# Macaron block: expert layers around linear attention and a quantised feed-forward

A Trainium2 kernel in raw Bass, and a series of changes to it. Each change is traced through the code, then its result is given.

The kernel runs an expert layer, linear attention, a quantised feed-forward and a second expert layer on 2048 tokens, held as 16 tiles of 128 in four groups. Each engine has its own instruction stream, and counted semaphores order the streams across shared SBUF tensors and eight PSUM banks. For each expert layer the tensor engine ranks tokens and sums expert counts by matmuls, and the vector engine turns the sums into positions and a list of 23 tile codes. In the second expert layer the first `SURE` = 5 codes are made early, from the first three groups, through small columns of `bank[7]` and the table `first_lists`. The scalar and tensor engines read that table into registers after `codes_ready` and `list_ready`, so that work on these tiles starts before the last group is routed.

## The inputs

The reference program's inputs, by name, type and shape:

~~~text
L0_attn_x: float32 [4, 512, 128]
L0_attn_ln1_g: float32 [128]
L0_attn_ln1_b: float32 [128]
L0_attn_wq: float32 [128, 128]
L0_attn_wk: float32 [128, 128]
L0_attn_wv: float32 [128, 128]
L0_attn_wo: float32 [128, 128]
L0_attn_ln2_g: float32 [128]
L0_attn_ln2_b: float32 [128]
L0_attn_w1: float32 [128, 512]
L0_attn_w2: float32 [512, 128]
L0_ffn_router_W: float32 [128, 8]
L0_ffn_router_b: float32 [8]
L0_ffn_W1: float32 [8, 128, 512]
L0_ffn_b1: float32 [8, 512]
L0_ffn_W2: float32 [8, 512, 128]
L0_ffn_b2: float32 [8, 128]
~~~

## The kernel

This version passes the check below. Parts that the changes do not touch are left out, as marked.

~~~python
import numpy as np
import concourse.bass as bass
from concourse import mybir
from contextlib import ExitStack
P = 128
D = 128
B = 4
S = 512
TOK = B * S
T = TOK // P
GT = S // P
NG = T // GT
NE = 8
F = 512
FC = F // P
H = 16
DH = D // H
LEVELS = 256
HALF = LEVELS // 2
NT = (TOK + NE * (P - 1)) // P
NV = NG * NE
TPE = TOK // P
TPE_BITS = TPE.bit_length() - 1
UPTO = [(S * (g + 1) + NE * (P - 1)) // P for g in range(NG)]
BACK = {18: (0, 1), 19: (2, 3), 21: (4, 5), 22: (6, 7)}
PICKED = 2 * GT
PARTS = 2
NV1 = PARTS * NE
SURE = (TOK - S - NE * (P - 1) + P - 1) // P
CODES = NE * TPE + 1
ALIGNED = 32
MEAN_AT, RSTD_AT, TOK_AT, LG_AT = D, D + 1, D + 2, D + 4
PW = LG_AT + NE
FILL = CODES * P * PW // P
UNROLL = 8
RING = 4
FIRST = 3
LEAD = 4
AHEAD = UNROLL + 2
UNPACED, STEP, PACED_BACK = 5, 1.53, 2
DEEP = 4
FILL_AT, FILL_PARTS = 10, 4
ROWS_BY_ACT = 4
ROWS_BY_POOL = 3
POOL_ROWS = 2
W2_BY_ACT = 3
H1_BY_POOL = 2
WARM_START, WARM_FRONT, WARM_ROUTE, WARM_GATHER, WARM_STEP, WARM_TAIL = 14, 6, 16, 14, 6, 10
EPS = 1e-5
MAGIC = 1.5 * 2.0 ** 23
W1_AT, B1_AT, B2_AT, W2_AT, EW = 0, F, F + FC, F + FC + D, F + FC + D + FC * D
CW = W2_AT
def bc(ap, shape):
    return ap.broadcast_to(list(shape))
def macaron_kernel(nc, x_d, g1_d, b1_d, wq_d, wk_d, wv_d, wo_d, g2_d, b2_d, w1_d, w2_d,
                   rw_d, rb_d, ew1_d, eb1_d, ew2_d, eb2_d, out_d):
    f32, bf16, f16 = mybir.dt.float32, mybir.dt.bfloat16, mybir.dt.float16
    i16, i32, u32 = mybir.dt.int16, mybir.dt.int32, mybir.dt.uint32
    ALU, ACT, AX = mybir.AluOpType, mybir.ActivationFunctionType, mybir.AxisListType.X
    x_v = x_d.rearrange("b (p j) d -> p b j d", j=GT)
    xn_scr = nc.dram_tensor("xn_scratch", [TOK, D], f32, kind="Internal").ap()
    xn_scr_v = xn_scr.rearrange("(b p j) d -> p b j d", b=NG, j=GT)
    slot_scr = nc.dram_tensor("slot_scratch", [NT * P, D], f32, kind="Internal").ap()
    slot_scr_v = slot_scr.rearrange("(k p) d -> p k d", p=P)
    row_scr = nc.dram_tensor("row_scratch", [CODES * P, PW], f32, kind="Internal").ap()
# ... lines 66 to 69 left out
    with ctx:
        def sb(name, shape, dt=f32):
            return ctx.enter_context(nc.sbuf_tensor(name, shape, dt))
        def sem(name):
            return ctx.enter_context(nc.semaphore(name))
# ... lines 75 to 105 left out
        rowid = sb("rowid", [P, P], f16)
        tileid = sb("tileid", [P, NT])
        token1 = sb("token1", [P, T])
        mhalf = sb("mhalf", [P, GT, 2])
        sel_end = sb("sel_end", [NV, NG, NE])
        sel_gap = sb("sel_gap", [NV, NG, NE])
        sel_step = sb("sel_step", [NV, NG, NE])
        add_step = sb("add_step", [NV, 2])
        whole = sb("whole", [1, NV])
        whole1 = sb("whole1", [1, NV1])
        ecapb = sb("ecapb", [P, GT, NE], bf16)
        ones_v = sb("ones_v", [NV, P])
        xnT = sb("xnT", [D, T, P])
        lg = sb("lg", [P, T, NE])
# ... lines 120 to 125 left out
        gate = sb("gate", [P, T])
        eid = sb("eid", [P, NT], i32)
        codei = sb("codei", [P, NT], i32)
        v3 = sb("v3", [P, T, NE])
        pos = sb("pos", [P, T])
# ... lines 131 to 141 left out
        off_row = sb("off_row", [P, ROWS_BY_ACT, P], f16)
        minus_token1 = sb("minus_token1", [P, T])
        srcu = sb("srcu", [P, NT], u32)
        Xg = sb("Xg", [P, UNROLL, D])
        ewc_own = sb("ewc_own", [P, UNROLL, CW])
        xT = sb("xT", [D, RING, P])
        hT = sb("hT", [P, RING, F])
        ysb = sb("ysb", [P, NT, D])
        Yg = xnT
        pay = sb("pay", [P, T, PW])
        ohsum = sb("ohsum", [P, NE], bf16)
        posu1 = sb("posu1", [P, T], u32)
        tcol1 = sb("tcol1", [NV1, 1])
        inv1 = sb("inv1", [NV1, NT])
        lists = sb("lists", [P, 2, ALIGNED], i32)
        first_lists = sb("first_lists", [NE, 2, ALIGNED], i32)
        hits_a = sb("hits_a", [P, 1])
        tcol_a = sb("tcol_a", [NE, 1])
        step_a = sb("step_a", [NE, 1])
        inv_a = sb("inv_a", [NE, SURE])
        ex1 = sb("ex1", [P, UNROLL, NE])
        sum1 = sb("sum1", [P, NT])
        gate1 = sb("gate1", [P, NT])
        h1 = sb("h1", [P, 2, GT, D])
        h1T = sb("h1T", [D, 2, S])
        eqrq = sb("eqrq", [D, 2, 2, S])
        eq, rq = eqrq[:, 0, :, :], eqrq[:, 1, :, :]
        Xp = eqrq[:, :, :, :].rearrange("p a b s -> p (a b s)")[:, 0:UNROLL * PW].rearrange("p (u w) -> p u w", w=PW)
        phiq = sb("phiq", [D, 2, S])
        ek = sb("ek", [P, 2, GT, D])
        rk = sb("rk", [P, 2, GT, D])
# ... lines 173 to 182 left out
        bank = [ctx.enter_context(nc.psum_tensor(f"bank{i}", [P, 512], f32)) for i in range(8)]
# ... lines 184 to 295 left out
        PICKS = [[(0, 2), (2, 2)], [(g, 1) for g in range(NG)]]
        def picks(m, g=NG - 1):
            return m * len(PICKS[0]) + 1 + [first + n > g for first, n in PICKS[m]].index(True)
        LN = [(kind, b) for kind in ("m0", "l", "m1") for b in range(B)]
        LN_AT = {k: i + 1 for i, k in enumerate(LN)}
        def uses(ahead):
            return len(range(ahead, NT, UNROLL))
        class Tile:
            def __init__(self, k):
                self.k, self.parity, self.slot = k, k % 2, k % RING
                self.ahead, self.round = k % UNROLL, k // UNROLL
        def load_list(eng, table, most):
            return nc.values_load_multi_w_load_instructions(
                table, [eng.engine], min_val=0, max_val=most,
                skip_runtime_bounds_check_because="the engine that makes the table clamps all of it to this range")[1]
        def within(value, most):
            return nc.s_assert_within(value, min_val=0, max_val=most, skip_runtime_bounds_check_because=
                                      "codes are clamped to 0 to 128, and 128 is taken as 127")
        def expert_of(code):
            return within(within(code - (code >> (TPE_BITS + 3)), NE * TPE - 1) >> TPE_BITS, NE - 1)
        def load_rows(eng, t, code):
            eng.dma_start(Xp[:, t.ahead, :], row_scr_v[bass.ds(code, 1), :, :].squeeze(0)).then_inc(xp_in[t.ahead], 16)
        def group_of(k):
            return [k < n for n in UPTO].index(True)
        def tiles_of(g):
            return UPTO[g] - (UPTO[g - 1] if g else 0)
        def load_w2(eng, experts):
            for e in experts:
                eng.dma_start(ew[:, e, W2_AT:EW].rearrange("p (c d) -> p c d", d=D),
                              ew2_d[e, :, :].rearrange("(c p) d -> p c d", p=P)).then_inc(w2_in, 16)
        def x3_count(b, j):
            return b + 1 if b < B - 2 else B - 1 + (b - (B - 2)) * GT + j
        def up_bank(k, c):
            return bank[6] if k + 1 == NT and c >= FC // 2 else bank[(2, 3, 7)[k % 3]]
        def ups_before_down(m, k):
            first = k + 2 if m == 0 and k > DEEP else k + 1
            return range(first, min(NT, k + (3 if m == 0 and k >= DEEP else 2)))
        def xn_bank(m, g):
            return 0 if m else g % 2
        def hidden_bank(c):
            return bank[(2, 3, 4, 1)[c]]
        def row_bank(b, j):
            if b + 2 < B:
                return bank[6 + b % 2]
            return bank[((6, 7, 2, 4), (7, 6, 1, 3))[b - (B - 2)][j]]
        def logits_bank(m, g):
            return 5 if m or g < 2 else 6
        block = ctx.enter_context(nc.Block(no_gpsimd_drain=True))
        @block.sync
        def _(sp):
# ... lines 346 to 356 left out
            def load_weights(t, e):
                sp.dma_start(ewc[t.ahead], ew[:, bass.ds(e, 1), 0:CW].squeeze(1)).then_inc(ewc_in[t.ahead], 16)
            def store_slots(k):
                sp.dma_start(slot_scr_v[:, k, :], ysb[:, k, :]).then_inc(y_stored[group_of(k)], 16)
            sp.wait_ge(whole_ready, 1)
            codes = load_list(sp, codei[0:1, 0:NT], NE * TPE - 1)
            sp.wait_ge(ew_in, 16 * 2)
            sp.wait_ge(ebias_ready, 1)
# ... lines 365 to 381 left out
            for at in range(0, FILL, T * D):
                n = min(T * D, FILL - at)
                sp.dma_start(row_fill_v[:, at:at + n], xn[:, :, :].rearrange("p t d -> p (t d)")[:, 0:n]).then_inc(fill_done, 16)
            sp.wait_ge(list_ready, 1)
# ... lines 386 to 407 left out
        def _(pool):
            chain = [0]
            def link(ins):
                chain[0] += 1
                ins.then_inc(pool_chain, 1)
                pool.wait_ge(pool_chain, chain[0])
# ... lines 414 to 419 left out
            g.memset(avg[:, :], 1.0 / D).then_inc(pool_chain, 1)
            g.memset(sel_end[:, :, :], 1.0).then_inc(pool_chain, 1)
            g.memset(sel_gap[:, :, :], 1.0).then_inc(pool_chain, 1)
            g.memset(sel_step[:, :, :], 0.0).then_inc(pool_chain, 1)
            g.memset(add_step[:, 0:1], 0.0).then_inc(pool_chain, 1)
            g.memset(add_step[:, 1:2], float(TPE)).then_inc(pool_chain, 1)
            g.memset(ones_v[:, :], 1.0).then_inc(pool_chain, 1)
            g.memset(whole[:, :], (P - 1.0) / P - 0.498046875).then_inc(pool_chain, 1)
            g.memset(whole1[:, NE:NV1], -0.498046875).then_inc(pool_chain, 1)
            g.memset(whole1[:, 0:NE], (P - 1.0) / P - 0.498046875).then_inc(pool_chain, 1)
            chain[0] += 15
            g.memset(mhalf[:, :, :], -0.5).then_inc(const_ready, 1)
# ... lines 432 to 438 left out
            def where(t, op, base, pattern, p, fill):
                return g.affine_select(out=t, in_=t, compare_op=op, fill=fill, base=base, pattern=pattern,
                                       channel_multiplier=p)
# ... lines 442 to 462 left out
            def normaliser(at):
# ... lines 464 to 473 left out
                if kind == "l":
                    g.tensor_scalar(nmean[:, a, :, :], mv[:, ts, 0:1], -1.0, None, ALU.mult).then_inc(pool_chain, 1)
                    chain[0] += 1
                    pool.wait_ge(pool_chain, chain[0])
# ... lines 478 to 539 left out
            def bring_back(group, j):
# ... lines 541 to 545 left out
                elif group + 1 < NG:
                    pool.wait_ge(y_ready, min(NT - 1, UPTO[group] + 1 + j))
                g.indirect_dma_start(out=Yg[:, t, :], out_offset=None, in_=slot_scr[0:UPTO[group] * P, :],
                                     in_offset=bass.IndirectOffsetOnAxis(ap=posu[:, t:t + 1], axis=0)
# ... lines 550 to 574 left out
            def scatter_rows(b, part=range(GT)):
                pool.wait_ge(pos_ready, b + 1)
                for j in part:
                    t = b * GT + j
                    g.indirect_dma_start(out=row_scr, out_offset=bass.IndirectOffsetOnAxis(ap=posu1[:, t:t + 1], axis=0),
                                         in_=pay[:, t, :], in_offset=None).then_inc(scattered[b], 16)
            def store_rows():
                for k in range(NT):
# ... lines 583 to 592 left out
            pool.wait_ge(w_in, 16 * 8)
            g.tensor_scalar(gb[:, 2:4], gb[:, 2:4], 10.0, None, ALU.mult).then_inc(gb_ready, 1)
            first_rows(2)
            g.tensor_scalar(ew[:, :, B1_AT:W2_AT], ew[:, :, B1_AT:W2_AT], 0.5, None, ALU.mult).then_inc(b2_halved, 1)
            first_rows(3)
            normaliser(LN_AT["l", 0] - 1)
# ... lines 599 to 616 left out
        def _(act):
            A = nc.scalar.activation
            def take_xn(m, g):
                act.wait_ge(xnT_ps, m * NG + g + 1)
                A(xnT[:, g * GT:(g + 1) * GT, :], bank[xn_bank(m, g)][:, :], ACT.Copy).then_inc(xnT_ready, 1)
# ... lines 622 to 626 left out
            def exponentials():
                act.wait_ge(lg_ready, picks(0))
                A(ex[:, :, :], lg[:, :, :], ACT.Exp).then_inc(ex_ready, 1)
            def chances(k):
                t = Tile(k)
                act.wait_ge(xp_in[t.ahead], 16 * (1 + t.round))
                A(ex1[:, t.ahead, :], Xp[:, t.ahead, LG_AT:PW], ACT.Exp).then_inc(ex1_ready, 1)
# ... lines 634 to 707 left out
            def norm1(b):
                act.wait_ge(h1T_ps, b + 1)
                A(h1T[:, b % 2, :], bank[0][:, :], ACT.Identity, scale=gb[:, 0:1], bias=gb[:, 1:2]
                  ).then_inc(h1T_ready, 1)
# ... lines 712 to 716 left out
            def take_kv(b):
# ... lines 718 to 722 left out
                A(vx[:, s, :, 0:D], bank[4][:, :].rearrange("p (t d) -> p t d", d=D), ACT.Copy).then_inc(v_out, 1)
            def take_q(b, attention=None):
                s = b % 2
                act.wait_ge(q_ps, b + 1)
                A(eq[:, s, :], bank[2][:, :], ACT.Exp)
                if attention is not None:
                    take_att(attention)
                A(rq[:, s, :], bank[2][:, :], ACT.Relu).then_inc(q_out, 1)
# ... lines 731 to 741 left out
            def lookup(b, chunks=range(FC)):
                for c in chunks:
                    act.wait_ge(level_ready, b * FC + c + 1)
                    A(actT[:, b % 2, c, :], level[:, c, :], ACT.Gelu_apprx_tanh, scale=0.1).then_inc(act_ready, 1)
            def take_att(b):
                act.wait_ge(attT_ps, b + 1)
                A(attT[:, b % 2, :], bank[1][:, :], ACT.Copy).then_inc(attT_ready, 1)
# ... lines 749 to 790 left out
            act.wait_ge(codes_ready, 1)
            codes = load_list(act, first_lists[0:1, 0, 0:SURE], CODES - 1)
            for g in range(NG - 1):
                act.wait_ge(scattered[g], 16 * GT)
            for k in range(SURE):
                load_rows(act, Tile(k), codes[k])
            experts(1)
        @block.tensor
        def _(pe):
            mm = nc.tensor.matmul
            def keep_warm(n):
                for _ in range(n):
                    mm(bank[2][:, :], ones_bf[:, :], bc(ones_bf[:, :].unsqueeze(1), [P, 4, P]), start=True, stop=True)
            pe.wait_ge(const_ready, 2)
            keep_warm(5)
            def turn_xn(m, g):
                if m == 0:
                    pe.wait_ge(x_in[g], 16)
                else:
                    pe.wait_ge(h2T_ready, B)
                if g >= 2 - m:
                    pe.wait_ge(xnT_ready, m * NG + g - 1 + m)
                for j in range(GT):
                    t = g * GT + j
                    if m == 1:
                        pe.wait_ge(x3_ready, x3_count(g, j))
                    last = nc.tensor.transpose(bank[xn_bank(m, g)][:, j * P:(j + 1) * P],
                                               pay[:, t, 0:D] if m else x[:, t, :], ident[:, :])
                last.then_inc(xnT_ps, 1)
            def turn_last(j):
                pe.wait_ge(x3_ready, x3_count(B - 1, j))
                if j == 0:
                    pe.wait_ge(xnT_ready, 2 * NG - 1)
                turned = nc.tensor.transpose(bank[0 if j < 2 else 4][:, j * P:(j + 1) * P],
                                             pay[:, T - GT + j, 0:D], ident[:, :])
                if j % 2 == 1:
                    turned.then_inc(xnT_ps, 1)
            def logits_last(n):
                pe.wait_ge(xnT_ready, 2 * NG + n)
                if n == 0:
                    pe.wait_ge(pos_ready, NG - 1)
                for j in range(2 * n, 2 * n + 2):
                    last = mm(bank[5][:, j * NE:(j + 1) * NE], xnT[:, T - GT + j, :], rwc[:, :], start=True, stop=True)
                if n == 1:
                    last.then_inc(logits_ps, 1)
# ... lines 836 to 844 left out
            def ranks():
                R = bank[3]
                pe.wait_ge(oh_ready, picks(0, 0))
                pe.wait_ge(const_ready, 10)
                mm(bank[5][0:NV, 0:1], whole[:, :], ones_v[0:1, 0:1], start=True, stop=False, skip_group_check=True)
                mm(bank[5][0:NV, 2:4], ident[0:NV, 0:NV], add_step[:, :], start=False, stop=False, skip_group_check=True)
                def spread(t):
                    return mm(R[:, (t + 1) * NE:T * NE], ones_bf[:, :], bc(oh[:, t, :].unsqueeze(1), [P, T - 1 - t, NE]),
                              start=False, stop=t == T - 2, skip_group_check=True)
                mm(R[:, 0:T * NE], ones_bf[0:1, :], bc(ecapb[0:1, 0, :].unsqueeze(1), [1, T, NE]),
                   start=True, stop=False, skip_group_check=True)
                mm(R[:, 0:PICKED * NE], before[:, :], oh[:, 0:PICKED, :], start=False, stop=False, skip_group_check=True)
                for t in range(PICKED):
                    spread(t)
                keep_warm(1)
                pe.wait_ge(oh_ready, picks(0))
                mm(bank[4][:, 4:5], oh[:, :, :].rearrange("p t e -> p (t e)"), ones_bf[:, 0:1], start=True, stop=True
                   ).then_inc(hits_ps, 1)
                mm(bank[6][:, 0:NT], ones_v[0:1, :], tileid[0:1, :], start=True, stop=False, skip_group_check=True)
                mm(R[:, PICKED * NE:T * NE], before[:, :], oh[:, PICKED:T, :], start=False, stop=False,
                   skip_group_check=True)
                spread(PICKED)
                spread(PICKED + 1)
                pe.wait_ge(sums_ready, 1)
                pe.wait_ge(hits_ready, 1)
                mm(bank[5][0:NV, 0:1], sums[:, :, :].rearrange("p g e -> p (g e)"), hits[:, :], start=False, stop=True,
                   skip_group_check=True).then_inc(counts_ps, 1)
                for t in range(PICKED + 2, T - 1):
                    last = spread(t)
                last.then_inc(rank_ps, 1)
            def tile_list():
                pe.wait_ge(tcol_ready, 1)
                mm(bank[5][0:NV, 2:3], sel_end[:, :, :].rearrange("v g e -> v (g e)"), tcol[:, :],
                   start=False, stop=True, skip_group_check=True)
                mm(bank[5][0:NV, 3:4], sel_step[:, :, :].rearrange("v g e -> v (g e)"), tcol[:, :],
                   start=False, stop=True, skip_group_check=True).then_inc(steps_ps, 1)
                keep_warm(1)
                pe.wait_ge(inv_ready, 1)
                mm(bank[6][:, 0:NT], ones_v[0:NV - 1, :], inv[0:NV - 1, :], start=False, stop=True,
                   skip_group_check=True).then_inc(code_ps, 1)
            def ranks1(b):
                ts = slice(b * GT, (b + 1) * GT)
                R = bank[5][:, GT * NE:2 * GT * NE]
                if b == NG - 1:
                    mm(bank[4][0:NV1, 0:1], whole1[:, :], ones_v[0:1, 0:1], start=True, stop=False, skip_group_check=True)
                    mm(bank[4][0:NV1, 2:4], ident[0:NV1, 0:NV1], add_step[0:NV1, :], start=False, stop=False,
                       skip_group_check=True)
                    mm(bank[6][:, 0:NT], ones_v[0:1, :], tileid[0:1, :], start=True, stop=False, skip_group_check=True)
                pe.wait_ge(oh_ready, picks(1, b))
                if b == 0:
                    pe.wait_ge(pay_ready, 2)
                if b == NG - 2:
                    mm(bank[7][0:(b + 1) * GT * NE, 0:1], oh[:, 0:(b + 1) * GT, :].rearrange("p t e -> p (t e)"),
                       ones_bf[:, 0:1], start=True, stop=True, skip_group_check=True).then_inc(hits_ps, 1)
                if b == NG - 1:
                    mm(bank[6][:, NT:NT + 1], oh[:, :, :].rearrange("p t e -> p (t e)"), ones_bf[:, 0:1],
                       start=False, stop=True, skip_group_check=True).then_inc(hits_ps, 1)
                mm(R, ones_bf[0:1, :], ecapb[0:1, :, :], start=True, stop=False, skip_group_check=True)
                mm(R, before[:, :], oh[:, ts, :], start=False, stop=False, skip_group_check=True)
                if b >= 1:
                    pe.wait_ge(ohsum_ready, b)
                    mm(R, ones_bf[:, :], bc(ohsum[:, :].unsqueeze(1), [P, GT, NE]), start=False, stop=False,
                       skip_group_check=True)
                for j in range(GT - 1):
                    last = mm(R[:, (j + 1) * NE:GT * NE], ones_bf[:, :],
                              bc(oh[:, b * GT + j, :].unsqueeze(1), [P, GT - 1 - j, NE]),
                              start=False, stop=j == GT - 2, skip_group_check=True)
                last.then_inc(rank1_ps, 1)
            def first_counts():
                rows = (NG - 1) * GT * NE
                pe.wait_ge(hits_ready, 2)
                mm(bank[7][0:NE, 2:3], whole1[:, NE:NV1], ones_v[0:1, 0:1], start=False, stop=False, skip_group_check=True)
                mm(bank[7][0:NE, 8:8 + SURE], ones_v[0:1, 0:NE], tileid[0:1, 0:SURE], start=False, stop=False,
                   skip_group_check=True)
                mm(bank[7][0:NE, 2:3], sums[0:rows, 1, :], hits_a[0:rows, :], start=False, stop=True, skip_group_check=True
                   ).then_inc(counts_ps, 1)
            def first_ends():
                pe.wait_ge(tcol_ready, 2)
                mm(bank[7][0:NE, 4:5], sel_end[0:NE, NG - 1, :], tcol_a[:, :], start=False, stop=True, skip_group_check=True
                   ).then_inc(steps_ps, 1)
            def first_codes():
                pe.wait_ge(inv_ready, 2)
                mm(bank[7][0:NE, 8:8 + SURE], ones_v[0:NE, 0:NE], inv_a[:, :], start=False, stop=True, skip_group_check=True
                   ).then_inc(code_ps, 1)
            def tile_list1():
                first = NG - PARTS
                pe.wait_ge(hits_ready, 3)
                mm(bank[4][0:NV1, 0:1], sums[:, 0:PARTS, :].rearrange("p g e -> p (g e)"), hits[:, :],
                   start=False, stop=True, skip_group_check=True).then_inc(counts_ps, 1)
                keep_warm(2)
                pe.wait_ge(tcol_ready, 3)
                mm(bank[4][0:NV1, 2:3], sel_end[0:NV1, first:NG, :].rearrange("v g e -> v (g e)"), tcol1[:, :],
                   start=False, stop=True, skip_group_check=True)
                mm(bank[4][0:NV1, 3:4], sel_step[0:NV1, first:NG, :].rearrange("v g e -> v (g e)"), tcol1[:, :],
                   start=False, stop=True, skip_group_check=True).then_inc(steps_ps, 1)
                keep_warm(2)
                pe.wait_ge(inv_ready, 3)
                mm(bank[6][:, 0:NT], ones_v[0:NV1 - 1, :], inv1[0:NV1 - 1, :], start=False, stop=True,
                   skip_group_check=True).then_inc(code_ps, 1)
            def sources():
                pe.wait_ge(inq_ready, 1)
# ... lines 946 to 960 left out
            def experts(m, e):
# ... lines 962 to 990 left out
                turn(0)
                keep_warm(2 if m else 1)
                up(0)
                turn(1)
# ... lines 995 to 1006 left out
            for g in range(NG):
                if g + 2 < NG:
                    turn_xn(0, g + 2)
                if g < 2:
                    keep_warm(1)
                logits(0, g)
                if g == 1:
# ... lines 1014 to 1016 left out
            tile_list()
            keep_warm(5)
            pe.wait_ge(eid_ready, 1)
            e = load_list(pe, eid[0:1, 0:NT], NE - 1)
            sources()
            keep_warm(11)
            experts(0, e)
            pe.wait_ge(w_in, 16 * 8)
            keep_warm(2)
            def turn1(b):
                if b == 1:
# ... lines 1028 to 1087 left out
            def up2(b, chunks=range(FC)):
                pe.wait_ge(h2T_ready, b + 1)
                if b == 0 and chunks[0] == 0:
                    pe.wait_ge(ffw_in, 16 * 2)
                for c in chunks:
                    n = b * FC + c
                    if b >= 1:
                        pe.wait_ge(level_ready, n - FC + 1)
                    mm(hidden_bank(c)[:, :], w1[:, c * P:(c + 1) * P], h1T[:, b % 2, :], start=True, stop=True
                       ).then_inc(u_ps, 1)
            def down2(b):
                if b >= 2:
                    pe.wait_ge(x3_ready, x3_count(B - 2, GT - 1) if b + 1 == B else x3_count(b - 2, GT - 1))
                pe.wait_ge(act_ready, (b + 1) * FC)
                for j in range(GT):
                    if j == 1 and b >= 1:
                        logits(1, b - 1)
                    if j == GT - 1 and b >= 1:
                        ranks1(b - 1)
                        if b + 1 == B:
                            turn_last(0)
                            turn_last(1)
                            first_counts()
                    if b + 2 == B and j >= 2:
                        pe.wait_ge(level_ready, (B - 1) * FC + (1, 3)[j - 2])
                    for c in range(FC):
                        last = mm(row_bank(b, j)[:, j * P:(j + 1) * P], actT[:, b % 2, c, j * P:(j + 1) * P],
                                  w2[:, c, :], start=c == 0, stop=c == FC - 1)
                    if j + 1 == GT or b + 2 >= B:
                        last.then_inc(w2_ps, 1)
            for b in range(B):
                keys_values(b)
                queries(b)
                if b == 0:
                    turn1(1)
                    sum_kv(b)
                else:
                    turn_att(b - 1)
# ... lines 1126 to 1131 left out
                numerators(b)
            up2(0, range(3))
            turn_att(B - 1)
            turn2(1)
            project(B - 1)
            up2(0, range(3, FC))
            up2(1)
            turn2(2)
            down2(0)
            turn2(3)
            for b in range(1, B):
                if b + 1 < B:
                    up2(b + 1)
                turn_xn(1, b - 1)
                down2(b)
            first_ends()
            turn_last(2)
            logits_last(0)
            first_codes()
            turn_last(3)
            keep_warm(3)
            logits_last(1)
            keep_warm(2)
            pe.wait_ge(list_ready, 1)
            e = load_list(pe, first_lists[0:1, 1, 0:SURE], NE - 1)
            keep_warm(4)
            ranks1(NG - 1)
            tile_list1()
            keep_warm(3)
            pe.wait_ge(list_ready, 2)
            e = e + load_list(pe, lists[0:1, 1, 0:NT - SURE], NE - 1)
            experts(1, e)
        @block.vector
        def _(dve):
            chain = [0]
            v = nc.vector
            def link(ins):
                chain[0] += 1
                ins.then_inc(dve_chain, 1)
                dve.wait_ge(dve_chain, chain[0])
# ... lines 1172 to 1183 left out
            def pick(m, g, n=1):
                ts, nt = slice(g * GT, (g + n) * GT), n * GT
                lg_at = pay[:, ts, LG_AT:PW] if m else lg[:, ts, :]
                scale = pay[:, ts, RSTD_AT:RSTD_AT + 1] if m else rstd[:, ts, 0:1]
                dve.wait_ge(logits_ps, m * NG + g + n)
                dve.wait_ge(rstd_ready, LN_AT[f"m{m}", g + n - 1])
                link(v.tensor_tensor(out=lg_at,
                                     in0=bank[logits_bank(m, g)][:, 0:nt * NE].rearrange("p (t e) -> p t e", e=NE),
                                     in1=bc(scale, [P, nt, NE]), op=ALU.mult))
                link(v.tensor_tensor(out=lg_at, in0=lg_at,
                                     in1=bc(rb[:, :].unsqueeze(1), [P, nt, NE]), op=ALU.add))
                link(v.tensor_reduce(lmax[:, ts], lg_at, AX, ALU.max))
                v.tensor_tensor(out=lg_at, in0=lg_at, in1=bc(lmax[:, ts].unsqueeze(2), [P, nt, NE]),
                                op=ALU.subtract).then_inc(lg_ready, 1)
                dve.wait_ge(lg_ready, picks(m, g))
                if m == 0 and g == 0:
                    dve.wait_ge(const_ready, 3)
                link(v.scalar_tensor_tensor(out=key[:, ts, :], in0=lg_at, scalar=0.0,
                                            in1=bc(prefer[:, :].unsqueeze(1), [P, nt, NE]),
                                            op0=ALU.is_ge, op1=ALU.mult))
                link(v.tensor_reduce(kmax[:, ts], key[:, ts, :], AX, ALU.max))
                v.tensor_tensor(out=oh[:, ts, :], in0=key[:, ts, :], in1=bc(kmax[:, ts].unsqueeze(2), [P, nt, NE]),
                                op=ALU.is_equal).then_inc(oh_ready, 1)
            def gates():
                dve.wait_ge(ex_ready, 1)
                link(v.tensor_reduce(psum_e[:, :], ex[:, :, :], AX, ALU.add))
                link(v.reciprocal(gate[:, :], psum_e[:, :]))
                link(v.tensor_scalar(gate[:, :], gate[:, :], 0.5, None, ALU.mult))
            def row_hits(tiles):
                for t in tiles:
# ... lines 1214 to 1220 left out
            def list_sources():
                dve.wait_ge(src_ps, 1)
                v.tensor_scalar(srcu[:, :], bank[4][:, 0:NT], 1.0, 0.0, ALU.subtract, ALU.max).then_inc(src_ready, 1)
            def route():
# ... lines 1225 to 1231 left out
                R = bank[3]
# ... lines 1233 to 1235 left out
                dve.wait_ge(steps_ps, 1)
                v.tensor_scalar(inv[:, :], tileid[0:NV, :], bank[5][0:NV, 2:3], bank[5][0:NV, 3:4], ALU.is_ge, ALU.mult
                                ).then_inc(inv_ready, 1)
                dve.wait_ge(dve_chain, pos_done)
# ... lines 1240 to 1246 left out
                dve.wait_ge(code_ps, 1)
                v.tensor_scalar(codei[:, :], bank[6][:, 0:NT], NE * TPE - 1.0, None, ALU.min).then_inc(whole_ready, 1)
                dve.wait_ge(whole_ready, 1)
                v.tensor_scalar(eid[:, :], codei[:, :], TPE_BITS, None, ALU.arith_shift_right).then_inc(eid_ready, 1)
                v.tensor_tensor(out=inq[:, :, :], in0=bc(bank[6][:, 0:NT].unsqueeze(1), [P, T, NT]),
                                in1=bc(qf[:, :].unsqueeze(2), [P, T, NT]), op=ALU.is_equal).then_inc(inq_ready, 1)
                row_hits(range(2, T - ROWS_BY_ACT - ROWS_BY_POOL))
                list_sources()
                link(v.tensor_tensor(out=kq[:, :, :], in0=inq[:, :, :], in1=bc(tileid[:, :].unsqueeze(1), [P, T, NT]),
                                     op=ALU.mult))
                link(v.tensor_reduce(ktok[:, :], kq[:, :, :], AX, ALU.add))
# ... lines 1258 to 1260 left out
            def place(b):
                ts = slice(b * GT, (b + 1) * GT)
                R = bank[5][:, GT * NE:2 * GT * NE].rearrange("p (t e) -> p t e", e=NE)
                dve.wait_ge(rank1_ps, b + 1)
                link(v.tensor_tensor(out=v3[:, ts, :], in0=R, in1=oh[:, ts, :], op=ALU.mult))
                with nc.allow_low_precision(reason="a sum of one whole number below 2 to the 14 and zeros"):
                    v.tensor_reduce(posu1[:, ts], v3[:, ts, :], AX, ALU.add).then_inc(pos_ready, 1)
                if b + 1 < NG:
                    with nc.allow_low_precision(reason="sums of up to 16 ones"):
                        v.tensor_reduce(ohsum[:, :], oh[:, 0:(b + 1) * GT, :].rearrange("p t e -> p e t"), AX, ALU.add
                                        ).then_inc(ohsum_ready, 1)
            def take_hits():
                dve.wait_ge(hits_ps, 3)
                v.tensor_copy(hits[:, :], bank[6][:, NT:NT + 1]).then_inc(hits_ready, 1)
            def first_hits():
                rows = (NG - 1) * GT * NE
                dve.wait_ge(hits_ps, 2)
                v.tensor_copy(hits_a[0:rows, :], bank[7][0:rows, 0:1]).then_inc(hits_ready, 1)
            def first_tiles():
                dve.wait_ge(counts_ps, 2)
                v.tensor_scalar(tcol_a[:, :], bank[7][0:NE, 2:3], MAGIC, MAGIC, ALU.add, ALU.subtract).then_inc(tcol_ready, 1)
                dve.wait_ge(tcol_ready, 2)
                return later(v.tensor_scalar(step_a[:, :], tcol_a[:, :], -1.0, float(TPE), ALU.mult, ALU.add))
            def first_steps(step_done):
                dve.wait_ge(dve_chain, step_done)
                dve.wait_ge(steps_ps, 2)
                v.tensor_scalar(inv_a[:, :], tileid[0:NE, 0:SURE], bank[7][0:NE, 4:5], step_a[:, 0:1], ALU.is_ge, ALU.mult
                                ).then_inc(inv_ready, 1)
            def first_list():
                dve.wait_ge(code_ps, 2)
                v.tensor_scalar(first_lists[0:NE, 0, 0:SURE], bank[7][0:NE, 8:8 + SURE], NE * TPE - 1.0, None, ALU.min
                                ).then_inc(codes_ready, 1)
                dve.wait_ge(codes_ready, 1)
                v.tensor_scalar(first_lists[0:NE, 1, 0:SURE], first_lists[0:NE, 0, 0:SURE], TPE_BITS, None, ALU.arith_shift_right
                                ).then_inc(list_ready, 1)
            def variances(b):
                ts = slice(b * GT, (b + 1) * GT)
                v.tensor_scalar(avar[:, ts, 0:1], pay[:, ts, RSTD_AT:RSTD_AT + 1], 1.0, EPS, ALU.mult, ALU.add
                                ).then_inc(a_var, 1)
            def deviations(b):
                ts = slice(b * GT, (b + 1) * GT)
                dve.wait_ge(a_guess, B + 1 + b - (B - 2))
                link(v.scalar_tensor_tensor(out=astep[:, :, 0:1], in0=aguess[:, ts, 0:1], scalar=-0.5, in1=aguess[:, ts, 0:1],
                                            op0=ALU.mult, op1=ALU.mult))
                link(v.tensor_tensor(out=astep[:, :, 0:1], in0=astep[:, :, 0:1], in1=avar[:, ts, 0:1], op=ALU.mult))
                v.scalar_tensor_tensor(out=pay[:, ts, RSTD_AT:RSTD_AT + 1], in0=astep[:, :, 0:1], scalar=1.5,
                                       in1=aguess[:, ts, 0:1], op0=ALU.add, op1=ALU.mult).then_inc(rstd_ready, 1)
            def list_tiles():
                dve.wait_ge(counts_ps, 3)
                v.tensor_scalar(tcol1[:, :], bank[4][0:NV1, 0:1], MAGIC, MAGIC, ALU.add, ALU.subtract).then_inc(tcol_ready, 1)
                dve.wait_ge(steps_ps, 3)
                v.tensor_scalar(inv1[:, :], tileid[0:NV1, :], bank[4][0:NV1, 2:3], bank[4][0:NV1, 3:4], ALU.is_ge, ALU.mult
                                ).then_inc(inv_ready, 1)
                dve.wait_ge(code_ps, 3)
                link(v.tensor_scalar(codei[:, :], bank[6][:, 0:NT], NE * TPE - 1.0, None, ALU.min))
                v.tensor_scalar(lists[:, 1, 0:NT - SURE], codei[:, SURE:NT], TPE_BITS, None, ALU.arith_shift_right
                                ).then_inc(list_ready, 1)
                v.tensor_scalar(lists[:, 0, 0:NT], bank[6][:, 0:NT], CODES - 1.0, None, ALU.min).then_inc(codes_ready, 1)
            def experts(m):
                def take_x(k):
# ... lines 1321 to 1417 left out
            def begin0(g):
                dve.wait_ge(x_in[g], 16)
                statistics("m0", g, x)
# ... lines 1421 to 1424 left out
            link(last)
            v.tensor_scalar(sums[:, :, :], sums[:, :, :], 1.0 / P, None, ALU.mult).then_inc(sums_ready, 1)
            begin0(0)
            begin0(1)
# ... lines 1429 to 1444 left out
            def phi(dst, e, r, done):
                v.scalar_tensor_tensor(out=dst, in0=e, scalar=1.0, in1=r, op0=ALU.min, op1=ALU.add).then_inc(done, 1)
            def second_batch_rows():
                dve.wait_ge(a_ready, 2)
# ... lines 1449 to 1460 left out
            def mask_kv(b):
# ... lines 1462 to 1465 left out
                v.tensor_tensor(out=KVm[:, s, 0:D], in0=bank[5][:, 0:D], in1=bmask[:, :, :].rearrange("p h e -> p (h e)"),
                                op=ALU.mult)
                v.tensor_scalar(KVm[:, s, D:D + H], hmask[:, :], bank[5][:, D:D + 1], None, ALU.mult
                                ).then_inc(KVm_ready, 1)
            def divide(b):
# ... lines 1471 to 1473 left out
                for j in range(2):
                    last = v.tensor_scalar(den[:, s, 2 * j:2 * j + 2, :], nd[j][:, :, D:D + H], 1e-6, None, ALU.add)
                link(last)
                link(v.reciprocal(rden[:, s, :, :], den[:, s, :, :]))
# ... lines 1478 to 1490 left out
            def begin2(b):
                dve.wait_ge(x2_ready, b + 1)
                statistics("l", b, xi)
            def quantise(b, chunks=range(FC)):
                for c in chunks:
                    n = b * FC + c
                    dve.wait_ge(u_ps, n + 1)
                    if b >= 1:
                        dve.wait_ge(act_ready, n - FC + 1)
                    v.tensor_scalar(level[:, c, :], hidden_bank(c)[:, :], -float(HALF), HALF - 1.0, ALU.max, ALU.min
                                    ).then_inc(level_ready, 1)
            finish_rstd(1)
# ... lines 1503 to 1535 left out
            for b in range(B - 2):
# ... lines 1537 to 1546 left out
                statistics("m1", b, pay[:, :, 0:D], pay[:, :, MEAN_AT:RSTD_AT + 1])
            def row_tile(b, j):
                t = b * GT + j
                dve.wait_ge(w2_ps, x3_count(b, j))
                v.tensor_tensor(out=pay[:, t, 0:D], in0=row_bank(b, j)[:, j * P:(j + 1) * P], in1=xi[:, t, :], op=ALU.add
                                ).then_inc(x3_ready, 1)
                dve.wait_ge(x3_ready, x3_count(b, j))
                return later(v.bn_stats(stat[:, j, :], pay[:, t, 0:D]))
            def row_statistics(b, stats_done):
                dve.wait_ge(dve_chain, stats_done)
                for j in range(GT):
                    last = v.bn_aggr(pay[:, b * GT + j, MEAN_AT:RSTD_AT + 1], stat[:, j, :])
                last.then_inc(stats_ready, 1)
                dve.wait_ge(stats_ready, LN_AT["m1", b])
            quantise(B - 1)
            dve.wait_ge(res_ready, B - 1)
            row_tile(B - 2, 0)
            pick(1, NG - 3)
            row_tile(B - 2, 1)
            row_tile(B - 2, 2)
            place(NG - 3)
            row_statistics(B - 2, row_tile(B - 2, 3))
            variances(B - 2)
            dve.wait_ge(res_ready, B)
            row_tile(B - 1, 0)
            deviations(B - 2)
            pick(1, NG - 2)
            row_tile(B - 1, 1)
            first_hits()
            place(NG - 2)
            step_done = first_tiles()
            row_tile(B - 1, 2)
            first_steps(step_done)
            stats_done = row_tile(B - 1, 3)
            first_list()
            row_statistics(B - 1, stats_done)
            variances(B - 1)
            deviations(B - 1)
            pick(1, NG - 1)
            take_hits()
            place(NG - 1)
            list_tiles()
            experts(1)
_INS = ['L0_attn_x', 'L0_attn_ln1_g', 'L0_attn_ln1_b', 'L0_attn_wq', 'L0_attn_wk', 'L0_attn_wv', 'L0_attn_wo',
        'L0_attn_ln2_g', 'L0_attn_ln2_b', 'L0_attn_w1', 'L0_attn_w2', 'L0_ffn_router_W', 'L0_ffn_router_b',
        'L0_ffn_W1', 'L0_ffn_b1', 'L0_ffn_W2', 'L0_ffn_b2']
_OUTS = [((B, S, D), 'float32')]
def kernel(**inputs):
    import numpy as _np
    import concourse.bacc as _bacc
    from concourse import mybir as _mybir
    from concourse.bass_utils import run_bass_kernel_spmd as _run
    nc = _bacc.Bacc("TRN2", target_bir_lowering=False, num_devices=1)
    arrays, args = {}, []
    for name in _INS:
        a = _np.ascontiguousarray(inputs[name])
        arrays[f"in_{name}_dram"] = a
        args.append(nc.dram_tensor(f"in_{name}_dram", a.shape, _mybir.dt.from_np(a.dtype), kind="ExternalInput").ap())
    for i, (shape, dtype) in enumerate(_OUTS):
        dt = _mybir.dt.from_np(_np.dtype(dtype))
        args.append(nc.dram_tensor(f"out_{i}_dram", shape, dt, kind="ExternalOutput").ap())
# ... lines 1608 to 1612 left out
~~~

## The check

Each version is built for the chip and then run in the instruction-level simulator with its race detector on. The run must end, and the outputs must be finite and agree with the reference within bounds. A version can fail by a data race (a PSUM bank conflict among them), a semaphore race, a deadlock, NaN or inf, wrong values, a read of memory that it has not written, or a refusal by the build. The simulator fills memory that was never written with NaN and refuses most reads of bytes that still belong to an earlier tile.

## Change 1, to the kernel above

~~~diff
--- before.py
+++ after.py
@@ -924,7 +924,7 @@
                    ).then_inc(steps_ps, 1)
             def first_codes():
                 pe.wait_ge(inv_ready, 2)
-                mm(bank[7][0:NE, 8:8 + SURE], ones_v[0:NE, 0:NE], inv_a[:, :], start=False, stop=True, skip_group_check=True
+                mm(bank[7][:, 8:8 + SURE], ones_v[0:NE, :], inv_a[:, :], start=False, stop=True, skip_group_check=True
                    ).then_inc(code_ps, 1)
             def tile_list1():
                 first = NG - PARTS
@@ -1107,7 +1107,6 @@
                         if b + 1 == B:
                             turn_last(0)
                             turn_last(1)
-                            first_counts()
                     if b + 2 == B and j >= 2:
                         pe.wait_ge(level_ready, (B - 1) * FC + (1, 3)[j - 2])
                     for c in range(FC):
@@ -1144,12 +1143,13 @@
                     up2(b + 1)
                 turn_xn(1, b - 1)
                 down2(b)
-            first_ends()
+            first_counts()
             turn_last(2)
             logits_last(0)
-            first_codes()
+            first_ends()
             turn_last(3)
             keep_warm(3)
+            first_codes()
             logits_last(1)
             keep_warm(2)
             pe.wait_ge(list_ready, 1)
@@ -1574,13 +1574,12 @@
             row_tile(B - 1, 1)
             first_hits()
             place(NG - 2)
+            row_tile(B - 1, 2)
             step_done = first_tiles()
-            row_tile(B - 1, 2)
+            row_statistics(B - 1, row_tile(B - 1, 3))
+            variances(B - 1)
             first_steps(step_done)
-            stats_done = row_tile(B - 1, 3)
             first_list()
-            row_statistics(B - 1, stats_done)
-            variances(B - 1)
             deviations(B - 1)
             pick(1, NG - 1)
             take_hits()
~~~

The change widens the `first_codes` matmul to all 128 partitions, issues `first_counts`, `first_ends` and `first_codes` later on the tensor engine, and reorders the matching vector steps. Two things are to be checked: whether every wait on `counts_ps`, `tcol_ready`, `steps_ps` and `inv_ready` can be met in the new order, and whether `bank[7][0:NE, 8:8 + SURE]` holds `tileid` plus the `inv_a` sums when `first_list` reads it.

`first_counts` waits for `hits_ready` 2, which `first_hits` raises after `hits_ps` 2 from `ranks1(NG - 2)` inside `down2(B - 1)`. `row_tile(B - 1, 2)`, now in front of `first_tiles`, needs `w2_ps` 9, raised at `j == 2`. So `counts_ps` 2 arrives, `first_tiles` raises `tcol_ready` to 2 and `first_ends` raises `steps_ps` to 2. Before `first_steps`, `row_tile(B - 1, 3)` needs `w2_ps` 10 from `j == 3`. `turn_last(2)` and `turn_last(3)` need `x3_ready` 9 and 10 from those two tiles. `logits_last(0)` also needs `pos_ready` 3, from `place(NG - 2)`, and `xnT_ready` 8, which in the old order too had to come before `first_codes`. `inv_ready` 2 follows; none of these waits looks ahead.

In `ranks1(NG - 2)` the hits matmul has `start=True` on 96 rows. By the Trainium skill's PSUM page that clears the written bits of `bank[7]` in quadrants 0 to 2. The `tileid` matmul therefore overwrites columns 8 to 12. `first_ends` writes column 4 with `start=False` and clears nothing, so `first_codes` adds the `inv_a` sums in rows 0 to 7. Its other partitions go unread, and `code_ps` 2 holds `first_list` back until the sums stand.

Verdict: it passes the check.

Result: the version passed the check.

## Change 2, on top of change 1

~~~diff
--- before.py
+++ after.py
@@ -154,7 +154,7 @@
         tcol1 = sb("tcol1", [NV1, 1])
         inv1 = sb("inv1", [NV1, NT])
         lists = sb("lists", [P, 2, ALIGNED], i32)
-        first_lists = sb("first_lists", [NE, 2, ALIGNED], i32)
+        first_lists = sb("first_lists", [P, 2, ALIGNED], i32)
         hits_a = sb("hits_a", [P, 1])
         tcol_a = sb("tcol_a", [NE, 1])
         step_a = sb("step_a", [NE, 1])
@@ -913,14 +913,13 @@
             def first_counts():
                 rows = (NG - 1) * GT * NE
                 pe.wait_ge(hits_ready, 2)
-                mm(bank[7][0:NE, 2:3], whole1[:, NE:NV1], ones_v[0:1, 0:1], start=False, stop=False, skip_group_check=True)
-                mm(bank[7][0:NE, 8:8 + SURE], ones_v[0:1, 0:NE], tileid[0:1, 0:SURE], start=False, stop=False,
-                   skip_group_check=True)
+                mm(bank[7][0:NE, 2:3], whole1[:, NE:NV1], ones_v[0:1, 0:1], start=True, stop=False, skip_group_check=True)
+                mm(bank[7][:, 8:8 + SURE], ones_v[0:1, :], tileid[0:1, 0:SURE], start=True, stop=False, skip_group_check=True)
                 mm(bank[7][0:NE, 2:3], sums[0:rows, 1, :], hits_a[0:rows, :], start=False, stop=True, skip_group_check=True
                    ).then_inc(counts_ps, 1)
             def first_ends():
                 pe.wait_ge(tcol_ready, 2)
-                mm(bank[7][0:NE, 4:5], sel_end[0:NE, NG - 1, :], tcol_a[:, :], start=False, stop=True, skip_group_check=True
+                mm(bank[7][0:NE, 4:5], sel_end[0:NE, NG - 1, :], tcol_a[:, :], start=True, stop=True, skip_group_check=True
                    ).then_inc(steps_ps, 1)
             def first_codes():
                 pe.wait_ge(inv_ready, 2)
@@ -1288,10 +1287,10 @@
                                 ).then_inc(inv_ready, 1)
             def first_list():
                 dve.wait_ge(code_ps, 2)
-                v.tensor_scalar(first_lists[0:NE, 0, 0:SURE], bank[7][0:NE, 8:8 + SURE], NE * TPE - 1.0, None, ALU.min
+                v.tensor_scalar(first_lists[:, 0, 0:SURE], bank[7][:, 8:8 + SURE], NE * TPE - 1.0, None, ALU.min
                                 ).then_inc(codes_ready, 1)
                 dve.wait_ge(codes_ready, 1)
-                v.tensor_scalar(first_lists[0:NE, 1, 0:SURE], first_lists[0:NE, 0, 0:SURE], TPE_BITS, None, ALU.arith_shift_right
+                v.tensor_scalar(first_lists[:, 1, 0:SURE], first_lists[:, 0, 0:SURE], TPE_BITS, None, ALU.arith_shift_right
                                 ).then_inc(list_ready, 1)
             def variances(b):
                 ts = slice(b * GT, (b + 1) * GT)
~~~

The change sets `start=True` on three `bank[7]` matmuls in `first_counts` and `first_ends`, and widens the `tileid` matmul, `first_lists` and `first_list` to 128 partitions. Two things are to be checked: whether the `tileid` values in `bank[7][:, 8:8 + SURE]` are added to when `first_codes` follows `first_ends`, and whether `bank[7][0:NE, 2:3]` holds the `whole1` term plus the `hits_a` sum.

`first_counts` writes `tileid` to `bank[7][:, 8:8 + SURE]` with `start=True`, setting the written bits of columns 8 to 12. Then `first_ends` writes `bank[7][0:NE, 4:5]`, also with `start=True`. Eight rows lie in one quadrant, and by the Trainium skill's PSUM page such a matmul clears the bits of the whole 2 KiB bank on partitions 0 to 31, not only its own column. `first_codes` comes later with `start=False`, finds columns 8 to 12 clear there and overwrites. Partition 0, the one `load_list` reads, holds the `inv_a` sums alone. Entry k lacks its k, so entries 1 to 4 name the wrong tiles, while `codei[:, SURE:NT]` starts at entry 5. Sure tiles are skipped, and their tokens get no expert result.

`bank[7][0:NE, 2:3]` is hit too: the `tileid` matmul clears column 2, so the `hits_a` matmul overwrites `whole1`. That alters `tcol_a` only for an expert whose fraction rounds up; the lost `tileid` spoils the table whatever the counts.

Verdict: it produces NaN or inf.

Result: the version produced NaN or inf.

~~~text
output 0 (4, 512, 128): relative error nan (under 2e-2 is asked for); farthest at (0, 0, 0): nan for -15.931032180786133; 65536 of 262144 elements are not finite
~~~

## Change 3, on top of change 1

~~~diff
--- before.py
+++ after.py
@@ -154,7 +154,7 @@
         tcol1 = sb("tcol1", [NV1, 1])
         inv1 = sb("inv1", [NV1, NT])
         lists = sb("lists", [P, 2, ALIGNED], i32)
-        first_lists = sb("first_lists", [NE, 2, ALIGNED], i32)
+        first_lists = sb("first_lists", [P, 2, ALIGNED], i32)
         hits_a = sb("hits_a", [P, 1])
         tcol_a = sb("tcol_a", [NE, 1])
         step_a = sb("step_a", [NE, 1])
@@ -924,7 +924,7 @@
                    ).then_inc(steps_ps, 1)
             def first_codes():
                 pe.wait_ge(inv_ready, 2)
-                mm(bank[7][:, 8:8 + SURE], ones_v[0:NE, :], inv_a[:, :], start=False, stop=True, skip_group_check=True
+                mm(bank[7][0:NE, 8:8 + SURE], ones_v[0:NE, 0:NE], inv_a[:, :], start=False, stop=True, skip_group_check=True
                    ).then_inc(code_ps, 1)
             def tile_list1():
                 first = NG - PARTS
~~~

The change declares `first_lists` with 128 partitions and narrows the `first_codes` matmul back to the first `NE` partitions of `bank[7]`. Two things are to be checked: whether every element of `first_lists` that is read has been written by `first_list`, and whether the narrowed matmul adds to the `tileid` values in all of `bank[7][0:NE, 8:8 + SURE]` that `first_list` reads.

`first_list` writes `first_lists[0:NE, 0, 0:SURE]` and then, after `dve.wait_ge(codes_ready, 1)`, `first_lists[0:NE, 1, 0:SURE]`, reading only the slice it has just written. The scalar engine loads `first_lists[0:1, 0, 0:SURE]` after `codes_ready` 1, and the tensor engine loads `first_lists[0:1, 1, 0:SURE]` after `list_ready` 1. Partition 0 and entries 0 to 4 are inside what was written. Partitions 8 to 127 of the larger tensor stay unwritten, and these reads do not touch them. A tensor takes 2 × 32 × 4 = 256 bytes on each partition under either declaration.

The hits matmul of `ranks1(NG - 2)` has `start=True` over 96 rows and clears the bits of `bank[7]` on partitions 0 to 95. The `tileid` matmul, with `start=False`, then overwrites columns 8 to 12 of rows 0 to 7 and sets their bits. `first_ends` has `start=False` and touches column 4. The narrowed matmul multiplies `ones_v[0:NE, 0:NE]` by the 8 by 5 `inv_a`, so its output is exactly 8 rows by 5 columns and adds to every element that `first_list` reads after `code_ps` 2.

Verdict: it passes the check.

Result: the version passed the check.
